# A change to a kernel

A Trainium2 kernel in raw Bass. Each change is traced through the code before it is run; then its result is given, and at the end why.

## The inputs

From the reference program:

~~~python
kernel_name = 'mk_flamingo_gated_d1_seqx_r4_7e499d'
~~~

The reference program's inputs, by name, type and shape:

~~~text
x: float32 [16, 128, 512]
ctx_2048: float32 [16, 128, 512]
g_xattn: float32 [1]
g_ffn: float32 [1]
L0_xattn_gamma: float32 []
L0_ffn_down_w: float32 [512, 256]
L0_ffn_down_b: float32 [256]
L0_ffn_up_w: float32 [256, 512]
L0_ffn_up_b: float32 [512]
L0_ffn_router_w: float32 [512, 8]
L0_ffn_router_b: float32 [8]
L0_ffn_shared_w1: float32 [256, 256]
L0_ffn_shared_b1: float32 [256]
L0_ffn_shared_w2: float32 [256, 256]
L0_ffn_shared_b2: float32 [256]
L0_ffn_core_w: float32 [512, 512]
L0_ffn_core_b: float32 [512]
L0_ffn_e0_w1: float32 [256, 256]
L0_ffn_e0_b1: float32 [256]
L0_ffn_e0_w2: float32 [256, 256]
L0_ffn_e0_b2: float32 [256]
L0_ffn_e1_w1: float32 [256, 512]
L0_ffn_e1_b1: float32 [512]
L0_ffn_e1_w2: float32 [512, 256]
L0_ffn_e1_b2: float32 [256]
L0_ffn_e2_w1: float32 [256, 768]
L0_ffn_e2_b1: float32 [768]
L0_ffn_e2_w2: float32 [768, 256]
L0_ffn_e2_b2: float32 [256]
L0_ffn_e3_w1: float32 [256, 1024]
L0_ffn_e3_b1: float32 [1024]
L0_ffn_e3_w2: float32 [1024, 256]
L0_ffn_e3_b2: float32 [256]
L0_ffn_e4_w1: float32 [256, 256]
L0_ffn_e4_b1: float32 [256]
L0_ffn_e4_w2: float32 [256, 256]
L0_ffn_e4_b2: float32 [256]
L0_ffn_e5_w1: float32 [256, 512]
L0_ffn_e5_b1: float32 [512]
L0_ffn_e5_w2: float32 [512, 256]
L0_ffn_e5_b2: float32 [256]
L0_ffn_e6_w1: float32 [256, 768]
L0_ffn_e6_b1: float32 [768]
L0_ffn_e6_w2: float32 [768, 256]
L0_ffn_e6_b2: float32 [256]
L0_ffn_e7_w1: float32 [256, 1024]
L0_ffn_e7_b1: float32 [1024]
L0_ffn_e7_w2: float32 [1024, 256]
L0_ffn_e7_b2: float32 [256]
~~~

## The kernel

This version passes the check below. Parts that the changes do not touch are left out, as marked.

~~~python
from contextlib import ExitStack
import numpy as np
import concourse.bass as bass
from concourse import mybir
F32 = mybir.dt.float32
F16 = mybir.dt.float16
U32 = mybir.dt.uint32
ALU = mybir.AluOpType
ACT = mybir.ActivationFunctionType
AX = mybir.AxisListType
P = 128
B, D, L = 16, 128, 512
NH, DH = 8, 16
QUADS = NH // 2
LB = L // P
SCALE = DH ** -0.5
EPS = 1e-5
HID = [256, 512, 768, 1024, 256, 512, 768, 1024]
E = len(HID)
LAT = 256
NT = sum(HID) // P
COST_LAMBDA = 1e-7
TILES = [h // P for h in HID] + [LAT // P]
FIRST = [sum(TILES[:e]) for e in range(E + 1)]
NTS = sum(TILES)
C_W1 = 0
C_W2 = C_W1 + NTS * LAT
C_DOWN = C_W2 + NTS * LAT
C_CORE = C_DOWN + LB * LAT
C_UP = C_CORE + LB * L
NCOL = C_UP + 2 * L
WCH = NCOL // B
R_ZERO = 127
R_MAX = 127
K_ID, K_M1, K_M2, K_ME, K_MO, K_PH, K_IOTA, K_COST, K_E = 0, 128, 256, 384, 385, 386, 388, 396, 428
NCONST = 460
class Tally:
    def __init__(self, sem, step=1):
        self.sem, self.step, self.value, self.at = sem, step, 0, {}
    def plan(self, *key, n=1):
        self.value += self.step * n
        self.at[key] = self.value
class Clock:
    def __init__(self, eng, period, setup, apart=False):
        self.eng, self.turn, self.period, self.setup = eng, None, period, setup
        self.apart = apart
    def wait(self, tally, *key, apart=False):
        if key not in tally.at:
            assert self.turn is None and key[0] < 0
            return
        v = tally.at[key]
        if self.turn is not None:
            later = (key[0] + self.period,) + key[1:]
            v = v + self.turn * (tally.at[later] - v)
            if apart or self.apart:
                v = self.eng.to_reg(v)
                self.eng.wait_ge(self.setup.sem, self.setup.value)
        self.eng.wait_ge(tally.sem, v)
    def index(self, n):
        return n if self.turn is None else n + self.turn * self.period
def pack(inputs):
    f = lambda a: np.asarray(a)
    kt = lambda w: f(w).reshape(-1, P, f(w).shape[1]).transpose(1, 0, 2)
    g = lambda n: inputs["L0_ffn_" + n]
    experts = [f"e{e}_" for e in range(E)] + ["shared_"]
    w1 = [kt(g(n + "w1")).reshape(P, 2, -1, P).transpose(0, 2, 1, 3).reshape(P, -1) for n in experts]
    w2 = [kt(g(n + "w2")).reshape(P, -1) for n in experts]
    rest = [kt(g(n)).reshape(P, -1) for n in ("down_w", "core_w", "up_w")]
    wall = np.ascontiguousarray(np.concatenate(w1 + w2 + rest, 1))
    col = lambda n: f(g(n)).reshape(-1, P).T
    bcol = np.ascontiguousarray(np.concatenate(
        [col(n + "b1") for n in experts] + [col("down_b")], 1))
    b2 = np.zeros((P, LAT), np.float32)
    for e in range(E):
        b2[e] = f(g(f"e{e}_b2"))
    b2[E] = f(g("shared_b2"))
    rw = np.zeros((P, LB, 32), np.float32)
    rw[:, :, :E] = kt(g("router_w"))
    return wall, bcol, b2, rw
def constants():
    c = np.zeros((P, NCONST), np.float32)
    c[:, K_ID:K_ID + P] = np.eye(P)
    for q in range(4):
        c[32 * q:32 * q + E, K_M1:K_M1 + E] = 1 - np.eye(E)
    c[0:E, K_M2:K_M2 + E] = 1
    c[E, K_M2 + E] = 0.1
    even = (np.arange(P) % 32) < DH
    c[:, K_ME], c[:, K_MO] = even, ~even
    c[:, K_PH] = -0.5
    c[:, K_IOTA:K_IOTA + E] = np.arange(E)
    c[:, K_COST:K_COST + 4 * E] = np.tile(np.float32(COST_LAMBDA) * np.array([2 * LAT * h for h in HID], np.float32), 4)
    c[:, K_E:K_E + 4 * E] = np.e
    return c
def program(nc, x, ctx_kv, gx, gf, gamma, wall, bcol, b2, rw, rb, upb, coreb, const, ones, out):
    att = nc.dram_tensor("att_scratch", [B, P, L], F32, kind="Internal").ap()
    sq = nc.dram_tensor("q_scratch", [B, 2, P, L], F16, kind="Internal").ap()
    sk = nc.dram_tensor("k_scratch", [B, 2, P, L], F16, kind="Internal").ap()
    sd = nc.dram_tensor("den_scratch", [B, 2, NH, L], F32, kind="Internal").ap()
    with ExitStack() as whole:
        ps = lambda n, s, c: c.enter_context(nc.psum_tensor(n, s, F32))
        sb = lambda n, s, d=F32, c=whole: c.enter_context(nc.sbuf_tensor(n, s, d))
        sem = lambda n: whole.enter_context(nc.semaphore(n))
        keep = {
            "cst": sb("cst", [P, NCONST]), "whi": sb("whi", [P, NCOL], F16), "wlo": sb("wlo", [P, NCOL], F16),
            "gate": sb("gate", [P, 6]),
            "X": sb("X", [P, G4, L]), "XA": sb("XA", [P, G4, L]), "u": sb("u", [P, G4, L]),
        }
        with ExitStack() as c:
            parts_a, ends = attention(nc, c, keep, sb, ps, sem, x, ctx_kv, gx, gf, gamma, wall, const, ones, att, sq, sk, sd)
        with ExitStack() as c:
            parts_b = ffn(nc, c, keep, sb, ps, sem, ends, x, att, bcol, b2, rw, rb, upb, coreb, out)
            block = c.enter_context(nc.Block())
            def both(name):
                def run(eng):
                    tail, rest = parts_b[name](eng)
                    parts_a[name](eng, tail)
                    rest()
                return run
            block.sync(both("sync"))
            block.tensor(both("tensor"))
            block.scalar(both("scalar"))
            block.vector(both("vector"))
            block.gpsimd(both("gpsimd"))
def attention(nc, c, keep, sb, ps, sem, x, ctx_kv, gx, gf, gamma, wall, const, ones, att, sq, sk, sd):
    cst, whi, wlo, gate = keep["cst"], keep["whi"], keep["wlo"], keep["gate"]
    ident = cst[:, K_ID:K_ID + P]
    A = lambda n, s, d=F32: sb(n, s, d, c)
    X, XA, u = keep["X"], keep["XA"], keep["u"]
    xt = [X[:, i, :] for i in range(2)]
    ct = [X[:, 2 + i, :] for i in range(2)]
    wst = [v[:, :, :].rearrange("p t q -> p (t q)")[:, 0:WCH] for v in (XA, u)]
    stacks = lambda i: [A(f"{n}{i}", [P, 2, QUADS, L], F16) for n in ("QS", "KS")] + [A(f"VT{i}", [P, LB, 2, QUADS, 32])]
    pair = [stacks(0)]
    qhl = [A(f"qhl{i}", [P, 2, L], F16) for i in range(2)]
    khl = [A(f"khl{i}", [P, 2, L], F16) for i in range(2)]
    qf, stats = A("qf", [P, L]), A("stats", [P, 6])
    pair.append(stacks(1))
    QS, KS, VT = zip(*pair)
    mx = A("mx", [P, 32])
    mrow = A("mrow", [16, P], F16)
    Pb = [A(f"P{i}", [P, L]) for i in range(8)]
    mv = [A(f"mv{i}", [P, 2]) for i in range(2)]
    ln = [A(f"ln{i}", [P, 4]) for i in range(2)]
    U = [A(f"U{g}", [P, L]) for g in range(2)]
    tn = A("tn", [P, L])
    cme = A("cme", [P, 2])
    dc, rc = A("dc", [P, NH * L // P]), A("rc", [P, NH * L // P])
    rd = A("rd", [P, L])
    ao = [A(f"ao{i}", [P, L]) for i in range(2)]
    nat = [ps(f"nat{i}", [P, 2, L], c) for i in range(2)]
    ring = [ps(f"ring{i}", [P, L], c) for i in range(3)]
    pv = ps("pv", [P, L], c)
    T = lambda n, step=1: Tally(sem(n), step)
    t_cst, t_gates, t_one, t_vt, t_gate = T("a_cst", 16), T("a_gates", 16), T("a_ones", 16), T("a_vt"), T("a_gate")
    t_set = [T(f"a_set{i}") for i in range(2)]
    t_x, t_c, t_wl = ([T(f"{n}_in{i}", 16) for i in range(2)] for n in ("x", "ctx", "w"))
    t_sq, t_sk = T("q_out", 16), T("k_out", 16)
    t_stk = [T(f"stack_in{g}", 16) for g in range(2)]
    t_m = [T(f"max_row_in{g}", 16) for g in range(2)]
    t_ds, t_dc, t_rs, t_rb = T("den_out", 16), T("den_in", 16), T("recip_out", 16), T("recip_in", 16)
    t_st = T("att_out", 16)
    t_nat, t_ring, t_pv = T("pe_nat"), T("pe_ring"), T("pe_pv")
    t_use, t_ev = T("act_ring"), T("act_evac")
    t_wh = T("act_whi")
    t_max, t_dve, t_pool = T("dve_max"), T("dve_small"), T("pool")
    t_cst.plan("all")
    STEPS, BEHIND = 8, 8
    def pe_jobs(w):
        jobs = []
        for s in range(STEPS):
            t, n = divmod(STEPS * w + s - BEHIND, STEPS)
            for half in range(2):
                if w < B:
                    jobs.append(("nat", w, 2 * s + half))
                if 0 <= t < B:
                    jobs += [("st", t, n, 2 * half), ("st", t, n, 2 * half + 1)]
            t, n = divmod(STEPS * w + s - BEHIND - 1, STEPS)
            if 0 <= t < B:
                jobs.append(("pv", t, n))
            if s == 0 and 1 <= w <= B:
                jobs.append(("m", w - 1, 1))
            if s == 1 and w < B:
                jobs += [("vt", w, 0), ("vt", w, 1)]
            if s == 5 and w < B:
                jobs.append(("m", w, 0))
        return jobs
    WINDOWS = range(B + 2)
    ring_keys = []
    for w in WINDOWS:
        for kind, *key in pe_jobs(w):
            if kind == "nat":
                t_nat.plan(*key); t_max.plan(*key)
            elif kind == "pv":
                t_pv.plan(*key)
                if key[1] % 4 == 3:
                    t_ev.plan(key[0], key[1] // 4)
            else:
                k = (key[0], kind, *key[1:])
                ring_keys.append(k)
                t_ring.plan(*k); t_use.plan(*k)
    place = {k: n for n, k in enumerate(ring_keys)}
    def dve_small(w):
        return ([(w + 1, "stats"), (w + 1, "aggr")] if w + 1 < B else []) + \
               ([(w - 2, "recip")] if w >= 2 else [])
    def pool_jobs(w):
        jobs = []
        if w + 1 < B:
            keys, queries = ("kh", "kl"), ("negm", "veps", "rstd", "rs", "qf", "qh", "ql")
            jobs += [(w + 1, n) for n in (queries + keys if w < 0 else keys + queries)]
        if w >= 2:
            jobs += [(w - 2, n) for n in ("na", "nb", "num")]
        if 0 <= w < B:
            jobs += [(w, "wlo")]
        if w >= 2:
            jobs += [(w - 2, "att")]
        return jobs
    for w in range(-1, B + 2):
        for k in dve_small(w):
            t_dve.plan(*k)
        for k in pool_jobs(w):
            t_pool.plan(*k)
        if w + 1 < B:
            for t_ in (t_x[(w + 1) % 2], t_c[(w + 1) % 2], t_sq, t_sk):
                t_.plan(w + 1)
            for g in range(2):
                t_stk[g].plan(w + 1, n=6)
        if 0 <= w < B:
            t_wl[w % 2].plan(w)
            t_wh.plan(w)
            for g in range(2):
                t_m[g].plan(w)
        if w >= 2:
            t_ds.plan(w - 2, n=2)
            t_rb.plan(w - 2)
            for t_ in (t_dc, t_rs, t_st):
                t_.plan(w - 2)
    def over_windows(eng, body, tail, apart=False):
        ck = Clock(eng, 2, t_cst, apart)
        for w in range(-1, 4):
            body(ck, w)
        with eng.Fori(0, (B - 6) // 2) as turn:
            ck.turn = turn
            body(ck, 4)
            body(ck, 5)
        ck.turn = None
        for w in range(B - 2, B + 2):
            tail.get(w, lambda: None)()
            body(ck, w)
    def sync(sp, tail):
        def stack(ck, b, g, side):
            scr, dst, parts, stored = ((sq, QS[b % 2], (0, 1, 0), t_sq), (sk, KS[b % 2], (0, 0, 1), t_sk))[side]
            ck.wait(stored, b)
            ck.wait(t_ring, b - 2, "st", 4 * g + 3, 3)
            if b < 2:
                sp.wait_ge(t_set[b].sem, 2)
            for n, part in enumerate(parts):
                src = scr[ck.index(b), part].rearrange("(j g d) q -> g d j q", g=2, d=DH)[g]
                sp.dma_start(dst[DH * n:DH * n + DH, g, :, :], src).then_inc(t_stk[g].sem, 16)
        def row_of_ones(i):
            sp.wait_ge(t_set[i].sem, 2)
            sp.dma_start(KS[i][R_MAX:R_MAX + 1, :, :, :].rearrange("o g j q -> o (g j q)"), ones).then_inc(t_one.sem, 16)
        def load_x(ck, b):
            ck.wait(t_pool, b - 2, "qf")
            sp.dma_start(xt[b % 2], x[ck.index(b)]).then_inc(t_x[b % 2].sem, 16)
        def load_ctx(ck, b):
            ck.wait(t_pool, b - 2, "kl")
            ck.wait(t_ring, b - 2, "vt", 1)
            sp.dma_start(ct[b % 2], ctx_kv[ck.index(b)]).then_inc(t_c[b % 2].sem, 16)
        def load_weights(ck, n):
            ck.wait(t_pool, n - 2, "wlo")
            sp.dma_start(wst[n % 2], wall[:, bass.ds(ck.index(n) * WCH, WCH)]).then_inc(t_wl[n % 2].sem, 16)
        def body(ck, w):
            b, t = w + 1, w - 2
            if w < 0:
                load_x(ck, 0)
                sp.dma_start(cst[:, :], const).then_inc(t_cst.sem, 16)
                load_ctx(ck, 0)
                for dst, src in ((gate[:, 0:1], gx.partition_broadcast(P)),
                                 (gate[:, 1:2], gf.partition_broadcast(P)), (gate[:, 2:3], gamma.partition_broadcast(P))):
                    sp.dma_start(dst, src).then_inc(t_gates.sem, 16)
                load_x(ck, 1)
                load_ctx(ck, 1)
                load_weights(ck, 0)
            if 0 <= w < B - 2:
                load_x(ck, w + 2)
            if 0 <= w < B - 1:
                load_weights(ck, w + 1)
            if t >= 0:
                ck.wait(t_ev, t, 1)
                for g in range(2):
                    r = DH * (1 - g)
                    sp.dma_start(sd[ck.index(t), 0].rearrange("(j g) q -> g j q", g=2)[g], U[g][r:P:32, :]).then_inc(t_ds.sem, 16)
            if 0 <= w < B - 2:
                load_ctx(ck, w + 2)
            if t >= 0:
                ck.wait(t_ds, t)
                ck.wait(t_dve, t - 1, "recip")
                sp.dma_start(dc[:, :], sd[ck.index(t), 0].rearrange("h (s q) -> (h s) q", s=P // NH)).then_inc(t_dc.sem, 16)
            if b < B:
                for side in ((0, 1) if w < 0 else (1, 0)):
                    scr, parts, t_, last = ((sq, qhl, t_sq, "ql"), (sk, khl, t_sk, "kl"))[side]
                    ck.wait(t_pool, b, last)
                    sp.dma_start(scr[ck.index(b)].rearrange("t p q -> p t q"), parts[b % 2][:, :, :]).then_inc(t_.sem, 16)
                stack(ck, b, 0, 0 if w < 0 else 1)
                stack(ck, b, 0, 1 if w < 0 else 0)
            if t >= 0:
                ck.wait(t_dve, t, "recip")
                sp.dma_start(sd[ck.index(t), 1].rearrange("h (s q) -> (h s) q", s=P // NH), rc[:, :]).then_inc(t_rs.sem, 16)
                ck.wait(t_rs, t)
                ck.wait(t_pool, t - 1, "att")
                sp.dma_start(rd[:, :], sd[ck.index(t), 1].unsqueeze(1).broadcast_to([NH, DH, L])).then_inc(t_rb.sem, 16)
                ck.wait(t_pool, t, "att")
                sp.dma_start(att[ck.index(t)], ao[t % 2][:, :]).then_inc(t_st.sem, 16)
            if b < B:
                stack(ck, b, 1, 1)
                stack(ck, b, 1, 0)
            if w < 0:
                row_of_ones(0)
                row_of_ones(1)
        over_windows(sp, body, tail, apart=True)
    def tensor(pe, tail):
        pe.wait_ge(t_cst.sem, 16)
        def ring_free(ck, key):
            n = place[key] - 3
            if n >= 0:
                ck.wait(t_use, *ring_keys[n])
        def body(ck, w):
            if w < 0:
                return
            for kind, b, *rest in pe_jobs(w):
                i = b % 2
                if kind == "nat":
                    k, = rest
                    g, j = k // 8, k % 8 // 2
                    if k % 8 == 0:
                        ck.wait(t_stk[g], b)
                    ck.wait(t_max, *((b, k - 2) if k >= 2 else (b - 1, k + 14)))
                    for h in range(2):
                        q0 = (2 * (k % 2) + h) * P
                        m = pe.matmul(nat[k % 2][:, h, :], QS[i][0:R_ZERO, g, j, q0:q0 + P], KS[i][0:R_ZERO, g, j, :],
                                      start=True, stop=True)
                    m.then_inc(t_nat.sem, 1)
                elif kind == "st":
                    s, j = rest
                    g, lb = s // 4, s % 4
                    if lb == 0 and j == 0:
                        ck.wait(t_m[g], b)
                        if b == 0 and g == 0:
                            pe.wait_ge(t_one.sem, 16 * 2)
                    key = (b, "st", s, j)
                    ring_free(ck, key)
                    pe.matmul(ring[place[key] % 3][:, :], KS[i][0:R_MAX + 1, g, j, lb * P:lb * P + P],
                              QS[i][0:R_MAX + 1, g, j, :], start=True, stop=True).then_inc(t_ring.sem, 1)
                elif kind == "pv":
                    s, = rest
                    g, lb = s // 4, s % 4
                    if s == 0:
                        ck.wait(t_use, b, "vt", 1)
                    if lb == 0:
                        ck.wait(t_ev, *((b, 0) if g else (b - 1, 1)))
                    ck.wait(t_use, b, "st", s, 3)
                    for j in range(QUADS):
                        m = pe.matmul(pv[32 * j:32 * j + 32, :], VT[i][:, lb, g, j, :], Pb[4 * (s % 2) + j][:, :],
                                      start=(lb == 0), stop=(lb == 3))
                    m.then_inc(t_pv.sem, 1)
                elif kind == "m":
                    g, = rest
                    key = (b, "m", g)
                    ck.wait(t_max, b, 8 * g + 7)
                    ring_free(ck, key)
                    pe.transpose(ring[place[key] % 3][0:16, 0:P], mx[:, 16 * g:16 * g + 16], ident).then_inc(t_ring.sem, 1)
                else:
                    a, = rest
                    key = (b, "vt", a)
                    if a == 0:
                        ck.wait(t_c[b % 2], b)
                    ring_free(ck, key)
                    for n in range(2):
                        lb = 2 * a + n
                        m = pe.transpose(ring[place[key] % 3][:, n * P:n * P + P], ct[i][:, lb * P:lb * P + P], ident)
                    m.then_inc(t_ring.sem, 1)
        over_windows(pe, body, tail)
    def scalar(act, tail):
        act.wait_ge(t_gates.sem, 16 * 3)
        act.activation(gate[:, 3:5], gate[:, 0:2], ACT.Tanh).then_inc(t_gate.sem, 1)
        act.wait_ge(t_vt.sem, 2)
        def max_row(ck, b, g):
            ck.wait(t_use, b, "m", g)
            act.dma_start(QS[b % 2][R_MAX:R_MAX + 1, g, :, :].rearrange("o j q -> o (j q)").rearrange("o (r p) -> o r p", p=P),
                          mrow[:, :]).then_inc(t_m[g].sem, 16)
        def body(ck, w):
            if w < 0:
                return
            row = None
            for kind, b, *rest in pe_jobs(w):
                i = b % 2
                if kind == "nat":
                    n, piece = rest[0] // 2 - 3, WCH // 4
                    if rest[0] % 2 == 0 and 0 <= n < 4:
                        if n == 0:
                            ck.wait(t_wl[w % 2], w)
                        m = act.copy(whi[:, bass.ds(ck.index(w) * WCH + n * piece, piece)], wst[w % 2][:, n * piece:(n + 1) * piece])
                        if n == 3:
                            m.then_inc(t_wh.sem, 1)
                    continue
                if kind == "pv":
                    s, = rest
                    if s % 4 == 3:
                        g = s // 4
                        ck.wait(t_pv, b, s)
                        ck.wait(t_pool, b - 1, "nb")
                        ck.wait(t_ds, b - 1)
                        act.copy(U[g][:, :], pv[:, :]).then_inc(t_ev.sem, 1)
                    continue
                key = (b, kind, *rest)
                bank = ring[place[key] % 3]
                ck.wait(t_ring, *key)
                if kind == "st":
                    s, j = rest
                    if j == 0:
                        ck.wait(t_pv, *((b, s - 2) if s >= 2 else (b - 1, s + 6)))
                    act.activation(Pb[4 * (s % 2) + j][:, :], bank[:, :], ACT.Exp).then_inc(t_use.sem, 1)
                    if row:
                        max_row(ck, *row)
                        row = None
                elif kind == "m":
                    g, = rest
                    if g == 1:
                        ck.wait(t_m[0], b)
                    else:
                        ck.wait(t_m[1], b - 1)
                    act.mul(mrow[:, :], bank[0:16, 0:P], -1.0).then_inc(t_use.sem, 1)
                    row = b, g
                else:
                    a, = rest
                    src = bank[:, 0:2 * P].rearrange("p (l j g d) -> p l g j d", l=2, g=2, d=DH)
                    for g in range(2):
                        m = act.copy(VT[i][:, 2 * a:2 * a + 2, g, :, DH * g:DH * g + DH], src[:, :, g, :, :])
                    m.then_inc(t_use.sem, 1)
            if row:
                max_row(ck, *row)
        over_windows(act, body, tail)
    def vector(dve, tail):
        dve.memset(KS[0][:, :, :, :], 0.0).then_inc(t_set[0].sem, 1)
        def small(ck, b, what):
            i = b % 2
            if what == "stats":
                ck.wait(t_x[b % 2], b)
                dve.bn_stats(stats[:, :], xt[i]).then_inc(t_dve.sem, 1)
            elif what == "aggr":
                ck.wait(t_dve, b, "stats", apart=True)
                dve.bn_aggr(mv[i][:, :], stats[:, :]).then_inc(t_dve.sem, 1)
            else:
                ck.wait(t_dc, b)
                ck.wait(t_rs, b - 1)
                dve.reciprocal(rc[:, :], dc[:, :]).then_inc(t_dve.sem, 1)
        def body(ck, w):
            todo = dve_small(w)
            if w < 0:
                small(ck, *todo.pop(0))
                small(ck, *todo.pop(0))
                dve.memset(QS[0][:, :, :, :], 0.0).then_inc(t_set[0].sem, 1)
            if 0 <= w < B:
                for k in range(16):
                    ck.wait(t_nat, w, k)
                    dve.tensor_reduce(mx[:, 2 * k:2 * k + 2], nat[k % 2][:, :, :], AX.X, ALU.max).then_inc(t_max.sem, 1)
                    if todo and (k in (1, 2) and todo[0][1] != "recip" or k == 9):
                        small(ck, *todo.pop(0))
            for job in todo:
                small(ck, *job)
            if w < 0:
                dve.memset(KS[1][:, :, :, :], 0.0).then_inc(t_set[1].sem, 1)
                dve.memset(QS[1][:, :, :, :], 0.0).then_inc(t_set[1].sem, 1)
        over_windows(dve, body, tail)
    def gpsimd(pool, tail):
        for i in range(2):
            pool.memset(VT[i][:, :, :, :, :], 1.0).then_inc(t_vt.sem, 1)
        pool.wait_ge(t_cst.sem, 16)
        def job(ck, b, what):
            i = b % 2
            done = lambda ins: ins.then_inc(t_pool.sem, 1)
            v, m = ln[i], mv[i]
            if what == "na":
                ck.wait(t_ev, b, 1)
                ck.wait(t_pool, b - 1, "att")
                done(pool.tensor_scalar(tn[:, :], U[0][:, :], cme[:, 0:1], 1.0, ALU.mult, ALU.mult))
            elif what == "nb":
                ck.wait(t_st, b - 2)
                done(pool.tensor_scalar(ao[i][:, :], U[1][:, :], cme[:, 1:2], 1.0, ALU.mult, ALU.mult))
            elif what == "num":
                ck.wait(t_pool, b, "nb")
                done(pool.tensor_tensor(tn[:, :], tn[:, :], ao[i][:, :], ALU.add))
            elif what == "att":
                ck.wait(t_rb, b)
                ck.wait(t_pool, b, "num")
                done(pool.tensor_tensor(ao[i][:, :], tn[:, :], rd[:, :], ALU.mult))
            elif what == "negm":
                ck.wait(t_dve, b, "aggr")
                done(pool.tensor_scalar(v[:, 0:1], m[:, 0:1], -1.0, None, ALU.mult))
            elif what == "veps":
                done(pool.tensor_scalar(v[:, 1:2], m[:, 1:2], EPS, None, ALU.add))
            elif what == "rstd":
                ck.wait(t_pool, b, "veps")
                done(pool.tensor_tensor(v[:, 2:3], v[:, 1:2], cst[:, K_PH:K_PH + 1], ALU.pow))
            elif what == "rs":
                ck.wait(t_pool, b, "rstd")
                done(pool.tensor_scalar(v[:, 3:4], v[:, 2:3], SCALE, None, ALU.mult))
            elif what == "qf":
                ck.wait(t_pool, b, "rs")
                done(pool.tensor_scalar(qf[:, :], xt[i], v[:, 0:1], v[:, 3:4], ALU.add, ALU.mult))
            elif what == "qh":
                ck.wait(t_pool, b, "qf")
                ck.wait(t_sq, b - 2)
                done(pool.tensor_scalar(qhl[i][:, 0, :], qf[:, :], 1.0, 1.0, ALU.mult, ALU.mult))
            elif what == "ql":
                ck.wait(t_pool, b, "qh")
                done(pool.tensor_tensor(qhl[i][:, 1, :], qf[:, :], qhl[i][:, 0, :], ALU.subtract))
            elif what == "kh":
                ck.wait(t_c[b % 2], b)
                ck.wait(t_sk, b - 2)
                done(pool.tensor_scalar(khl[i][:, 0, :], ct[i], 1.0, 1.0, ALU.mult, ALU.mult))
            elif what == "kl":
                ck.wait(t_pool, b, "kh")
                done(pool.tensor_tensor(khl[i][:, 1, :], ct[i], khl[i][:, 0, :], ALU.subtract))
            elif what == "wlo":
                ck.wait(t_wh, b)
                cols = bass.ds(ck.index(b) * WCH, WCH)
                done(pool.tensor_tensor(wlo[:, cols], wst[i], whi[:, cols], ALU.subtract))
        def body(ck, w):
            for k in pool_jobs(w):
                tail.get(k, lambda: None)()
                job(ck, *k)
            if w < 0:
                pool.wait_ge(t_gate.sem, 1)
                pool.tensor_tensor(gate[:, 5:6], gate[:, 3:4], gate[:, 2:3], ALU.mult).then_inc(t_gate.sem, 1)
                pool.wait_ge(t_gate.sem, 2)
                pool.tensor_scalar(cme[:, 0:2], cst[:, K_ME:K_ME + 2], gate[:, 5:6], None, ALU.mult).then_inc(t_gate.sem, 1)
                pool.wait_ge(t_gate.sem, 3)
        over_windows(pool, body, tail, apart=True)
    def free_stacks(eng):
        eng.wait_ge(t_ring.sem, t_ring.at[B - 2, "st", 7, 3])
    def free_early(eng):
        eng.wait_ge(t_ring.sem, t_ring.at[B - 2, "st", 7, 3])
        eng.wait_ge(t_pv.sem, t_pv.at[B - 2, 7])
        eng.wait_ge(t_sq.sem, t_sq.value)
        eng.wait_ge(t_sk.sem, t_sk.value)
    def free_products(eng):
        eng.wait_ge(t_pv.sem, t_pv.value)
        eng.wait_ge(t_use.sem, t_use.value)
        eng.wait_ge(t_ev.sem, t_ev.value)
    def free_hosts(eng):
        eng.wait_ge(t_pool.sem, t_pool.at[B - 1, "wlo"])
        eng.wait_ge(t_ring.sem, t_ring.at[B - 1, "vt", 1])
    def free_all(eng):
        eng.wait_ge(t_st.sem, t_st.value)
    def stored(eng, b):
        eng.wait_ge(t_st.sem, t_st.at[b,])
    def scores_read(eng):
        eng.wait_ge(t_max.sem, t_max.value)
    return ({"sync": sync, "tensor": tensor, "scalar": scalar, "vector": vector, "gpsimd": gpsimd},
            {"stacks": free_stacks, "early": free_early, "products": free_products, "hosts": free_hosts, "all": free_all,
             "stored": stored, "scores": scores_read})
ORDER = [3, 7, E, 2, 6, 1, 5, 0, 4]
SEQ = [(e, n) for e in ORDER for n in range(TILES[e])]
G4 = 4
NG = B // G4
def ffn(nc, c, keep, sb, ps, sem, ends, x, att, bcol, b2, rw, rb, upb, coreb, out):
    cst, whi, wlo, gate = keep["cst"], keep["whi"], keep["wlo"], keep["gate"]
    ident = cst[:, K_ID:K_ID + P]
    A = lambda n, s, d=F32: sb(n, s, d, c)
    X, XA, u = keep["X"], keep["XA"], keep["u"]
    uh, ul = A("uh", [P, LB, L], F16), A("ul", [P, LB, L], F16)
    bc, b2s, rws = A("bc", [P, NTS + 2]), A("b2s", [P, LAT]), A("rws", [P, LB, 32])
    rbb, tb, lp = A("rbb", [P, G4, E]), A("tb", [P, L]), A("lp", [P, L])
    gb, zs, Z = A("gb", [P, NT]), A("zs", [P, LAT]), A("Z", [P, LAT])
    st, mv, lnv = A("st4", [P, G4, 6]), A("mv4", [P, G4, 2]), A("ln4", [P, 2, G4])
    uf = A("uf", [P, LB, L])
    gbs = XA[:, :, :].rearrange("p t q -> p (t q)").bitcast(F16)
    gbh, gbl = (gbs[:, k * NT * 32:(k + 1) * NT * 32].rearrange("p (n c) -> p n c", c=32) for k in range(2))
    gf_, gh, gl = A("gf", [P, 2, L]), A("gh", [P, 2, L], F16), A("gl", [P, 2, L], F16)
    lg, pe_, pp, t8, t8i = A("lg", [P, G4, E]), A("pexp", [P, G4, E]), A("pp", [P, G4, E]), A("top", [P, G4, 8]), A("topi", [P, G4, 8], U32)
    red = A("red", [P, 8, G4])
    tif, m1, m2 = A("tif", [P, G4, 2]), A("m1", [P, G4, E]), A("m2", [P, G4, E])
    Gp, GT = A("Gp", [P, G4, P]), A("GT", [P, L])
    af = [A(f"af{i}", [P, L]) for i in range(3)]
    ah = [A(f"ah{i}", [P, L], F16) for i in range(3)]
    al = [A(f"al{i}", [P, L], F16) for i in range(3)]
    acc = A("acc", [P, G4, LAT])
    guh, gul = A("guh", [P, LB, L], F16), A("gul", [P, LB, L], F16)
    XB = A("XB", [P, G4, L])
    oh, ol = A("oh", [P, 2, L], F16), A("ol", [P, 2, L], F16)
    Y = [ps(f"Y{i}", [P, G4, LAT], c) for i in range(2)]
    H = [ps(f"H{i}", [P, L], c) for i in range(4)]
    T = lambda n, step=1: Tally(sem(n), step)
    t_in, t_xx, t_o = T("f_in", 16), T("f_x", 16), T("f_out", 16)
    t_in.plan("all", n=6)
    t_pe, t_act, t_dve, t_pool = T("f_pe"), T("f_act"), T("f_dve"), T("f_pool")
    NA = len(SEQ)
    LAG = 2
    PE_FRONT = {29: ("lg", 0), 30: ("lt", 0), 31: ("h", 0), 33: ("h", 1)}
    pe_ops = []
    for n in range(NA + LAG):
        if n < NA:
            pe_ops.append(("a", n))
        if n == 3:
            pe_ops.append(("gt", 0))
        if n >= LAG:
            pe_ops.append(("y", n - LAG))
        if 24 <= n < 24 + LB:
            pe_ops.append(("uT", n - 24))
        if n in PE_FRONT:
            pe_ops.append(PE_FRONT[n])
    pe_ops += [("core", 0), ("ot", 0), ("ot", 1), ("core", 1), ("fin", 0), ("fin", 1), ("core", 2), ("fin", 2), ("core", 3), ("fin", 3)]
    ring = [("fin", k[1]) if k[0] == "core" else k for k in pe_ops if k[0] not in ("y", "fin")]
    bank = {k: n % 4 for n, k in enumerate(ring)}
    bank["fin", G4 - 1] = 1
    ACT_EMPTIES = ("uT", "lg", "h", "a", "gt")
    def y_last(e):
        return SEQ.index((e, TILES[e] - 1))
    act_ops = []
    for n in range(NA):
        act_ops.append(("a", n))
        if n in (4, 6, 8, 10):
            act_ops.append(("gu", (n - 4) // 2))
        if n == 3:
            act_ops.append(("gt", 0))
        if 24 <= n < 24 + LB:
            act_ops.append(("uT", n - 24))
        if n in PE_FRONT and PE_FRONT[n][0] != "lt":
            act_ops.append(PE_FRONT[n])
    act_ops += [("ot", 0), ("ot", 1)]
    router = ["lred", "lb", "lmx", "lsub", "psum", "prcp", "pp"] + [f"max{t}" for t in range(G4)] + \
             [f"idx{t}" for t in range(G4)] + ["tif", "dz", "e1", "g1", "g2", "m1", "m2", "G1", "G2"]
    steps = {31: router[:4], 36: router[4:11], 37: router[11:17], 38: router[17:]}
    dve_ops = [("r", "G")]
    for n in range(NA):
        dve_ops.append(("al", n))
        if n in (5, 7, 9, 11):
            dve_ops.append(("gul", (n - 5) // 2))
        if n >= 3 and SEQ[n - 3][1] == TILES[SEQ[n - 3][0]] - 1:
            dve_ops += [("acc", SEQ[n - 3][0], t) for t in range(G4)]
        if 14 <= n < 14 + G4:
# ... lines 643 to 672 left out
    FRONT = ("x1", "stats", "aggr", "negm", "rstd", "u", "uT", "uh", "ul", "lg", "lt", "h", "gh", "gl", "r", "pexp", "e2")
    def ahead(op):
        return int(op[0] in FRONT and op != ("r", "G"))
    def of_group(ops, r):
        if r < 0:
            late = {("pexp", 0): 1, ("gh", 0): 2, ("pexp", 1): 3, ("gh", 1): 4, ("pexp", 2): 5, ("pexp", 3): 5, ("e2", 0): 6}
            ops = sorted(ops, key=lambda op: 6 if op[0] == "r" and op[1] not in router[:4] else late.get(op, 0))
        for op in ops:
            if 0 <= r + ahead(op) < NG:
                yield (r + ahead(op), *op)
# ... lines 683 to 691 left out
    def first_front(eng, ops, do, *names):
        for k in of_group(ops, -1):
            if k[1] in (names or LATE):
                do(Clock(eng, 1, t_in), *k)
    LATE = set(FRONT) - {"x1", "stats", "aggr", "negm", "rstd", "u", "uT", "e2"}
    def over_groups(eng, ops, do, apart=False):
        ck = Clock(eng, 1, t_in, apart)
        ended = False
        for k in of_group(ops, 0):
            if k[1] in ("guh", "gul", "xb", "ot") and not ended:
                ends["all"](eng)
                ended = True
            do(ck, *k)
        with eng.Fori(0, NG - 2) as turn:
            ck.turn = turn
            for k in of_group(ops, 1):
                do(ck, *k)
        ck.turn = None
        for k in of_group(ops, NG - 1):
            do(ck, *k)
    def sync(sp):
        def loads(ck, r):
            for t in range(G4):
                ck.wait(t_pool, r - 1, "xb", t)
            ck.wait(t_dve, r - 1, "stats", G4 - 1)
            ck.wait(t_pool, r - 1, "u", G4 - 1)
            rows = bass.ds(ck.index(r) * G4, G4)
            sp.dma_start(X[:, :, :], x[rows].rearrange("t p q -> p t q")).then_inc(t_xx.sem, 16)
            sp.dma_start(XA[:, :, :], att[rows].rearrange("t p q -> p t q")).then_inc(t_xx.sem, 16)
        def body(ck, r):
            if r + 1 < NG:
                loads(ck, r + 1)
            for t in range(G4):
                ck.wait(t_dve, r, "fin", t)
                sp.dma_start(out[ck.index(r) * G4 + t], XB[:, t, :]).then_inc(t_o.sem, 16)
        ck = Clock(sp, 1, t_in, apart=True)
        def before_16():
            ends["hosts"](sp)
            ends["stored"](sp, G4 - 1)
            loads(ck, 0)
            ends["stacks"](sp)
            for dst, src in ((bc[:, :], bcol), (b2s[:, :], b2), (rws[:, :, :], rw), (tb[:, :], upb.partition_broadcast(P)),
                             (lp[:, :], coreb.partition_broadcast(P)),
                             (rbb[:, :, :], rb.unsqueeze(0).broadcast_to([G4, E]).partition_broadcast(P))):
                sp.dma_start(dst, src).then_inc(t_in.sem, 16)
        def rest():
            sp.wait_ge(t_z.sem, 4)
            ends["all"](sp)
            body(ck, 0)
            with sp.Fori(0, NG - 2) as turn:
                ck.turn = turn
                body(ck, 1)
            ck.turn = None
            body(ck, NG - 1)
            sp.wait_ge(t_o.sem, t_o.value)
        return {B: before_16}, rest
    def tensor(pe):
        def three(dst, wc, mh, ml, first, last, swap=False, skip=False):
            for n, (a, b) in enumerate(((whi, mh), (wlo, mh), (whi, ml))):
                l, r = (b, a[:, wc]) if swap else (a[:, wc], b)
                m = pe.matmul(dst, l, r, start=first and n == 0, stop=last and n == 2, skip_group_check=skip)
            return m
        def bias_products(lo, hi):
            for n in range(lo, hi, 4):
                for k, (g_, w_, q) in enumerate((g_, w_, q) for g_, w_ in ((gbh, whi), (gbl, whi), (gbh, wlo)) for q in range(4)):
                    wc = slice(C_W2 + (n + q) * LAT, C_W2 + (n + q + 1) * LAT)
                    m = pe.matmul(Y[0][32 * q:32 * q + 32, 0, :], g_[:, n + q, :], w_[:, wc],
                                  start=(n == 0 and k < 4), stop=(n == NT - 4 and k >= 8))
            return m
        def last_user(ck, r, key):
            same = [k for k in ring if bank[k] == bank[key]]
            p, turn = same.index(key), r - ahead(key)
            before = [(turn + ahead(k), k) for k in reversed(same[:p])] + [(turn - 1 + ahead(k), k) for k in reversed(same)]
            for group, k in before:
                if 0 <= group < NG:
                    reader = t_act if k[0] in ACT_EMPTIES else t_dve
                    return ck.wait(reader, group, *(("r", "lred") if k[0] == "lt" else k))
        def do(ck, r, name, i):
            key = (name, i) if name != "core" else ("fin", i)
            if key in bank and not (name == "fin"):
                last_user(ck, r, key)
            if name != "y":
# ... lines 774 to 808 left out
            elif name == "y":
                e, n = SEQ[i]
                o = ORDER.index(e)
                if i == 0 and r == 0:
                    pe.wait_ge(t_z.sem, 7)
                if n == 0:
# ... lines 815 to 820 left out
                for t in range(G4):
                    first = n == 0 and t % 2 == 0
                    dst = Y[o % 2][:, t, :]
                    if e == E and n == 0:
                        if t == 0:
                            ck.wait(t_act, r, "gt", 0)
# ... lines 827 to 896 left out
        def before_17():
            ends["early"](act)
            act.wait_ge(t_in.sem, t_in.value)
            act.activation(gb[:, :], bc[:, 0:NT], ACT.Gelu).then_inc(t_z.sem, 1)
        def rest():
            first_front(act, act_ops, do, "uT")
            act.wait_ge(t_zp.sem, 1)
            ends["products"](act)
            first_front(act, act_ops, do)
            act.wait_ge(t_z.sem, 4)
            act.copy(zs[:, :], Y[0][:, 0, :]).then_inc(t_z.sem, 1)
            act.wait_ge(t_z.sem, 6)
            act.copy(Z[:, :], Y[1][:, 0, :]).then_inc(t_z.sem, 1)
            over_groups(act, act_ops, do)
        return {B + 1: before_17}, rest
    def vector(dve):
        wide = lambda v: v.unsqueeze(2).broadcast_to([P, G4, E])
        R = lambda n: red[:, n, :]
        iota = cst[:, K_IOTA:K_IOTA + E].unsqueeze(1).broadcast_to([P, G4, E])
        def route(ck, r, what):
# ... lines 917 to 952 left out
            if what == "e1":
                ck.wait(t_pool, r, "e2", 0)
                return dve.tensor_scalar(R(5), R(4), 1.0, None, ALU.add)
            if what == "g1":
                own("e1")
# ... lines 958 to 974 left out
            return dve.tensor_tensor(Gp[:, :, 0:E], m1[:, :, :], m2[:, :, :], ALU.add)
        def do(ck, r, name, i, t=None):
            if name == "ul":
                ck.wait(t_act, r, "uT", i)
# ... lines 979 to 994 left out
            elif name == "acc":
# ... lines 996 to 1001 left out
                if o == 0:
                    ck.wait(t_pe, r - 1, "ot", 1)
                    ck.wait(t_dve, r, "r", "G")
                    m = dve.tensor_scalar(a, y, Gp[:, t, e:e + 1], None, ALU.mult)
                else:
                    ck.wait(t_dve, r, "acc", ORDER[o - 1], t)
# ... lines 1008 to 1028 left out
        def before_16():
            ends["stacks"](dve)
            first_front(dve, dve_ops, do, "stats", "aggr")
            dve.memset(gbh[:, :, :], 0.0).then_inc(t_zd.sem, 1)
            dve.memset(gbl[:, :, :], 0.0).then_inc(t_zd.sem, 1)
            dve.wait_ge(t_in.sem, t_in.value)
            dve.tensor_tensor(rbb[:, :, :], rbb[:, :, :], cst[:, K_COST:K_COST + G4 * E].rearrange("p (t e) -> p t e", t=G4),
                              ALU.subtract).then_inc(t_zd.sem, 1)
        def before_17():
            dve.wait_ge(t_zd.sem, 3)
            dve.wait_ge(t_z.sem, 1)
            for e in range(E):
                n = slice(FIRST[e], FIRST[e] + TILES[e])
                m = dve.tensor_copy(gbh[:, n, e], gb[:, n])
            m.then_inc(t_z.sem, 1)
            dve.wait_ge(t_z.sem, 2)
            for e in range(E):
                n = slice(FIRST[e], FIRST[e] + TILES[e])
                m = dve.tensor_tensor(gbl[:, n, e], gb[:, n], gbh[:, n, e], ALU.subtract)
            m.then_inc(t_z.sem, 1)
        def rest():
            ends["products"](dve)
            dve.memset(Gp[:, :, :], 0.0).then_inc(t_zd.sem, 1)
            dve.wait_ge(t_zd.sem, 4)
            dve.memset(Gp[:, :, E:E + 1], 1.0).then_inc(t_zd.sem, 1)
            dve.wait_ge(t_zd.sem, 5)
            first_front(dve, dve_ops, do)
            over_groups(dve, dve_ops, do)
        return {B: before_16, B + 1: before_17}, rest
    def gpsimd(pool):
        cast = lambda dst, src, by=1.0: pool.tensor_scalar(dst, src, by, 1.0, ALU.mult, ALU.mult)
        base = cst[:, K_E:K_E + G4 * E]
        def do(ck, r, name, i):
# ... lines 1062 to 1089 left out
            elif name == "negm":
                ck.wait(t_dve, r, "aggr", G4 - 1)
                m = pool.tensor_scalar(lnv[:, 0, :], mv[:, :, 0], -1.0, 1.0, ALU.mult, ALU.mult)
            elif name == "rstd" and i == 0:
                m = pool.tensor_scalar(lnv[:, 1, :], mv[:, :, 1], EPS, None, ALU.add)
            elif name == "rstd":
                ck.wait(t_pool, r, "rstd", 0)
# ... lines 1097 to 1102 left out
        def before_att_14():
            first_front(pool, pool_ops, do, "x1", "negm", "rstd", "u")
            pool.wait_ge(t_in.sem, t_in.value)
            pool.tensor_tensor(tb[:, :], tb[:, :], lp[:, :], ALU.add).then_inc(t_zp.sem, 1)
            pool.wait_ge(t_zp.sem, 1)
            pool.tensor_scalar(tb[:, :], tb[:, :], gate[:, 4:5], 1.0, ALU.mult, ALU.mult).then_inc(t_zp.sem, 1)
        def rest():
            first_front(pool, pool_ops, do, "e2")
            over_groups(pool, pool_ops, do, apart=True)
        def before_att_15():
            pool.wait_ge(t_zp.sem, 2)
            ends["products"](pool)
            first_front(pool, pool_ops, do)
        return {(B - 2, "att"): before_att_14, (B - 1, "att"): before_att_15}, rest
    return {"sync": sync, "tensor": tensor, "scalar": scalar, "vector": vector, "gpsimd": gpsimd}
def kernel(**inputs):
# ... lines 1119 to 1129 left out
    args = {n: nc.dram_tensor(f"in_{n}", a.shape, mybir.dt.from_np(a.dtype), kind="ExternalInput").ap()
            for n, a in data.items()}
    out = nc.dram_tensor("out_0", (B, D, L), F32, kind="ExternalOutput").ap()
# ... lines 1133 to 1136 left out
~~~

## The check

Each version is built for the chip and then run in the instruction-level simulator with its race detector on. The run must end, and the outputs must be finite and agree with the reference within bounds. A version can fail by a data race, a semaphore race, a deadlock, NaN or inf, wrong values, a read of memory that it has not written, or a refusal by the build. The simulator fills memory that was never written with NaN and refuses most reads of bytes that still belong to an earlier tile.

## Change 1, to the kernel above

~~~diff
--- before.py
+++ after.py
@@ -164,7 +164,7 @@
     t_wh = T("act_whi")
     t_max, t_dve, t_pool = T("dve_max"), T("dve_small"), T("pool")
     t_cst.plan("all")
-    STEPS, BEHIND = 8, 8
+    STEPS, BEHIND = 8, 7
     def pe_jobs(w):
         jobs = []
         for s in range(STEPS):
@@ -181,7 +181,7 @@
                 jobs.append(("m", w - 1, 1))
             if s == 1 and w < B:
                 jobs += [("vt", w, 0), ("vt", w, 1)]
-            if s == 5 and w < B:
+            if s == 4 and w < B:
                 jobs.append(("m", w, 0))
         return jobs
     WINDOWS = range(B + 2)
@@ -204,11 +204,11 @@
                ([(w - 2, "recip")] if w >= 2 else [])
     def pool_jobs(w):
         jobs = []
+        if w >= 2:
+            jobs += [(w - 2, n) for n in ("na", "nb", "num")]
         if w + 1 < B:
             keys, queries = ("kh", "kl"), ("negm", "veps", "rstd", "rs", "qf", "qh", "ql")
             jobs += [(w + 1, n) for n in (queries + keys if w < 0 else keys + queries)]
-        if w >= 2:
-            jobs += [(w - 2, n) for n in ("na", "nb", "num")]
         if 0 <= w < B:
             jobs += [(w, "wlo")]
         if w >= 2:
~~~

### Trace

1. The diff, hunk by hunk.
   - `BEHIND = 8` becomes 7. This moves "st" and "pv" jobs one step earlier in `pe_jobs`, and with them `ring_keys`, `place`, the three `ring` banks, and the planned values of `t_ring`, `t_use`, `t_pv`, `t_ev`.
   - `("m", w, 0)` moves from s = 5 to s = 4. It touches a `ring` bank, `mrow`, row 127 of `QS`, and `t_m[0]`.
   - In `pool_jobs`, "na", "nb", "num" of batch w-2 move before the key and query jobs. This touches `tn`, `ao`, `U` and the `t_pool` values.

2. Job schedule by hand, from `divmod(STEPS * w + s - BEHIND, STEPS)`.
   - Window 0, s = 0 to 6: the argument is -7 to -1, so t = -1 and there is no "st".
   - Window 0, s = 7: the argument is 0, so t = 0, n = 0: st(0,0,0..3) appears in window 0.
   - Window 1: s = 0 to 6 give st(0,1..7), and s = 7 gives st(1,0).
   - "pv" uses 8w+s-8, so window 1 runs pv(0,0..7).
   - Window 16 ends with st(15,1..7) and pv(15,0..7).
   - Under the old constant, window 0 held no "st" at all.

3. Is the maximum ready for m(w,0) at s = 4? It waits `ck.wait(t_max, b, 8 * g + 7)`. nat 7 is issued at s = 3, and the vector loop reduces it without needing anything later. PE can therefore pass this wait.

4. Do the ring banks and loop counts stay periodic? From window 1 to 15 each window has 32 st, 2 m and 2 vt, which is 36 ring jobs, and 36 % 3 = 0. Windows 4 and 5 in the loop thus keep the banks given by `place[key] % 3`, and every `later` key differs by 72. References reach back only to windows that are already full, such as (3,"st",3,3) from window 4. This closes.

5. Are `Pb` halves overwritten early? ACT waits `(b, s - 2) if s >= 2 else (b - 1, s + 6)`. For st(b,0) in window b at s = 7 that is pv(b-1,6), issued at s = 6 of the same window. The order st(n+1) before pv(n) is unchanged. No cycle arises here.

6. Who supplies row 127 of `QS` before st(0,0,0)? PE, at lb = 0 and j = 0, executes `ck.wait(t_m[g], b)`: `t_m[0]` at least 16. The only increment is in `max_row`: `.then_inc(t_m[g].sem, 16)`, issued from ACT.
   - ACT at m(0,0) does `act.mul(mrow...)` and only sets `row = b, g`.
   - The call `max_row(ck, *row)` stands in two places: after an "st" activation, and at the end of the window's body.
   - The question is which comes first in window 0.

7. Walk of ACT in window 0 after m(0,0) at s = 4.
   - Steps 5 and 6 hold only nat jobs. Their branch copies pieces of `whi` and ends in `continue`, past the flush.
   - Step 7 brings nat 14, then st(0,0,0).
   - ACT reaches `ck.wait(t_ring, *key)` for (0,"st",0,0) with `row` still (0,0) and no DMA issued.
   - That wait needs PE's matmul for st(0,0,0), and PE holds that matmul until `t_m[0]` is 16.
   - `t_m[0]` rises only through `max_row`, which ACT calls after the activation that follows this very wait.
   - Each engine's stream runs in program order here, so neither side moves. No other line increments `t_m[0]`, and no earlier "st" exists in window 0 to flush `row`. The cycle is closed.

8. Does the same occur in later windows? In window 1, m(1,0) at s = 4 is followed by st(0,6) at s = 5, whose row was delivered already; its activation flushes `row` before st(1,0) at s = 7. The fault is confined to window 0, and window 0 always runs.

9. The pool reorder: na(w-2) waits `t_ev` (w-2,1), copied after pv(w-2,7), which belongs to window w-1. kh(w+1) now starts after that copy. PE work of window w-1 needs stacks only up to batch w-1, whose keys were made in window w-2, so no cycle forms. nb waits `t_st` of b-2, which follows att(b-2), two windows earlier. `tn` keeps its wait on att of b-1, and num still waits nb. This hunk is sound on the printed lines.

10. Weighing: data ordering, counts and the pool hunk close. The cycle in step 7, PE on `t_m[0]` and ACT on `t_ring`, is certain on every schedule and comes in window 0. No access before it is seen to race. The forecast is that the run stops with engines waiting on each other.

Verdict before the run: it deadlocks (chance of passing: 3 in 100).

### Result

The version deadlocked.

~~~text
DeadlockException: Deadlock detected!
simulate(): machine quiescent with 23 timeline(s) still parked — deadlock:
  core 0 I-125: parked on SemWait { wait: SyncWait { sync_type: semaphore, id: 125, ant_name: Some("pe_ring"), wait_mode: sem_ge_imm, wait_value: Some(18), wait_reg: None }, receive_overhead_ns: 0 }
  core 0 I-6111: parked on SemWait { wait: SyncWait { sync_type: semaphore, id: 125, ant_name: Some("pe_ring"), wait_mode: sem_ge_imm, wait_value: Some(4), wait_reg: None }, receive_overhead_ns: 8 }
  core 0 I-800: parked on SemWait { wait: SyncWait { sync_type: semaphore, id: 117, ant_name: Some("max_row_in0"), wait_mode: sem_ge_imm, wait_value: Some(16), wait_reg: None }, receive_overhead_ns: 12 }
  core 0 I-8168: parked on SemWait { wait: SyncWait { sync_type: semaphore, id: 124, ant_name: Some("pe_nat"), wait_mode: sem_ge_imm, wait_value: Some(16), wait_reg: None }, receive_overhead_ns: 7 }
[cut]
~~~

## Trying a fix

Step 7 of the trace found this fault. PE is parked on `max_row_in0` for 16, and ACT on `pe_ring` for 4: two "vt" and one "m" precede st(0,0,0). The repair must issue the pending row before ACT's wait for any "st" job.

~~~diff
--- before.py
+++ after.py
@@ -415,4 +415,7 @@
                 key = (b, kind, *rest)
                 bank = ring[place[key] % 3]
+                if row and kind == "st":
+                    max_row(ck, *row)
+                    row = None
                 ck.wait(t_ring, *key)
                 if kind == "st":
@@ -421,7 +424,4 @@
                         ck.wait(t_pv, *((b, s - 2) if s >= 2 else (b - 1, s + 6)))
                     act.activation(Pb[4 * (s % 2) + j][:, :], bank[:, :], ACT.Exp).then_inc(t_use.sem, 1)
-                    if row:
-                        max_row(ck, *row)
-                        row = None
                 elif kind == "m":
                     g, = rest
~~~

ACT now waits only for its own `mul` before issuing the row, so `t_m[0]` can reach 16 before ACT waits for st(0,0,0). Counts, bank order and the waits that guard `mrow` stay as they were. The earlier DMA writes row 127 of a stack whose last readers PE has already passed. The pool order also closes. The main risk is a hidden fault at the handover to the left-out lines, which looks small. Chance of passing: 88 in 100.

The patched version passed the check.

The patched version passed, which confirms that flushing the row before ACT's wait frees window 0; it was not run on a chip. The patch cures the fault and keeps all three hunks. "before ACT's wait for any "st" job" asks too much: only the wait for st(0,0,0) needed it. No other printed place needs mending.

## Why change 1 failed

The rule comes from the code and the message: on an in-order engine, an action that another engine needs must not stand behind a wait on what that engine can do only after that action. With `BEHIND = 8`, window 0 held no "st", so the flush at the end of the body came first. A chip would hang too (not run); the Trainium skill's "Debugging Trainium Hangs" lists unsatisfiable semaphore waits as a cause.

The trace in hindsight. Step 1 is wrong in one detail: the order of the "pv" jobs is unchanged, so the planned values of `t_pv` and `t_ev` stay as they were, and of these four only those of `t_ring` and `t_use` change. Nothing later rests on it. Steps 6 and 7 decided the case and hold. The patched version keeps `BEHIND = 7`, "m" at s = 4 and the new pool order, and it passed, which bears out steps 4, 5 and 9 for the three hunks together. Step 8's order was not run as it stood: the failing version stopped in window 0, and the patch moves the flush in later windows too. No step rested on left-out lines.

To carry over. When a change moves the consumer of a deferred action earlier, check in each window that the action is issued before its engine waits on that same consumer. Test the first window separately, because later ones may contain other jobs that flush it.
